# A change to a kernel

A Trainium2 kernel in raw Bass. Each change is traced through the code before it is run; then its result is given, and at the end why.

## The inputs

From the reference program:

~~~python
kernel_name = 'mk_perceiver_d1_seqx_r8_60ffd0'
~~~

The reference program's inputs, by name, type and shape:

~~~text
x: float32 [1, 128, 512]
ctx_4096: float32 [1, 2048, 512]
L0_xattn_Wq: float32 [1536, 512]
L0_xattn_Wk: float32 [384, 512]
L0_xattn_Wv: float32 [384, 512]
L0_xattn_Wo: float32 [512, 1536]
L0_attn_W_in: float32 [2048, 512]
L0_attn_conv_w: float32 [1024, 4]
L0_attn_conv_b: float32 [1024]
L0_attn_Wx: float32 [64, 1024]
L0_attn_dt_ln_w: float32 [32]
L0_attn_b_ln_w: float32 [16]
L0_attn_c_ln_w: float32 [16]
L0_attn_Wdt: float32 [1024, 32]
L0_attn_dt_bias: float32 [1024]
L0_attn_A: float32 [1024, 16]
L0_attn_D_param: float32 [1024]
L0_attn_W_out: float32 [512, 1024]
L0_ffn_gate_w: int32 [512, 1792]
L0_ffn_gate_z: int32 [4, 1792]
L0_ffn_gate_s: float32 [4, 1792]
L0_ffn_up_w: int32 [512, 1792]
L0_ffn_up_z: int32 [4, 1792]
L0_ffn_up_s: float32 [4, 1792]
L0_ffn_down_w: int32 [1792, 512]
L0_ffn_down_z: int32 [14, 512]
L0_ffn_down_s: float32 [14, 512]
~~~

## The kernel

This version passes the check below. Parts that the changes do not touch are left out, as marked.

~~~python
from contextlib import ExitStack
import concourse.bass as bass
from concourse import mybir
F32 = mybir.dt.float32
F32R = mybir.dt.float32r
I32 = mybir.dt.int32
ALU = mybir.AluOpType
ACT = mybir.ActivationFunctionType
AX_X = mybir.AxisListType.X
P = 128
T = 128
D = 512
KD = D // P
CTX = 2048
S = CTX + T
KV, G, HD = 4, 4, 96
HK = HD + 1
VW = HD + 2
CH = 256
NCH = 1 + CTX // CH
KT = S // P
NT = KV * KT
LAG = 4
NP = LAG + 1
DI = 1024
DT = DI // P
N = 16
R = 32
TAPS = 4
I = 1792
IT = I // P
GI = 4
ZC = 448
DVE_STEPS = ((2, 5, 8, 11, 14), (2, 5, 8, 11, 14), (2, 5, 8, 11, 14), (1, 3, 5, 7, 9, 11, 13, 15))
DT_B_C = ((0, R), (R, R + N), (R + N, R + 2 * N))
SCALE = float(HD) ** -0.5
LN_EPS = 1e-5
RMS_EPS = 1e-6
def chunk_cols(j):
    return (CTX, CTX + T) if j == 0 else ((j - 1) * CH, j * CH)
def build(nc, A, out):
    with ExitStack() as ctx:
        count = [0]
        def sem(name):
            return ctx.enter_context(nc.semaphore(name))
        def bank(name):
            return ctx.enter_context(nc.psum_tensor(name, [P, 512], F32))
        def at(offset, name, shape, dt=F32):
            with ExitStack() as hold:
                if offset:
                    count[0] += 1
                    hold.enter_context(nc.sbuf_tensor(f"skip{count[0]}", [P, offset // 4], F32))
                return hold.enter_context(nc.sbuf_tensor(name, shape, dt))
        class Row:
            def __init__(self, start):
                self.at = start
            def put(self, name, shape, dt=F32):
                n = 4
                for s in shape[1:]:
                    n *= s
                t = at(self.at, name, shape, dt)
                self.at += (n + 31) // 32 * 32
                return t
# ... lines 64 to 84 left out
        KH = keys.put("KH", [HK, KV, S], F32R)
        kl_at = keys.at
        KL = keys.put("KL", [HK, KV, S], F32R)
        vh_at = keys.at
        VH = keys.put("VH", [P, KV, KT, VW], F32R)
        vl_at = keys.at
        VL = keys.put("VL", [P, KV, KT, VW], F32R)
        q_at = keys.at
        QH = keys.put("QH", [HK, KV, G * T], F32R)
        QL = keys.put("QL", [HK, KV, G * T], F32R)
        r_at = keys.at
        proj = Row(r_at)
        WKH, WKL, WVH, WVL = [proj.put(n, [P, KD, KV * HD], F32R) for n in ("WKH", "WKL", "WVH", "WVL")]
        HH = [proj.put(f"HH{i}", [P, KD, CH], F32R) for i in range(2)]
        HL = [proj.put(f"HL{i}", [P, KD, CH], F32R) for i in range(2)]
# ... lines 100 to 102 left out
        PR = [att.put(f"PR{i}", [P, G * T]) for i in range(3)]
        PH = [att.put(f"PH{i}", [P, G * T], F32R) for i in range(NP)]
        PL = [att.put(f"PL{i}", [P, G * T], F32R) for i in range(NP)]
        WO = [att.put(f"WO{i}", [HD, G, D]) for i in range(2)]
# ... lines 107 to 110 left out
        ZB = D * 4
        z_b = [at(o, f"z_b{i}", [P, D], I32) for i, o in enumerate((q_at, q_at + 4 * ZB, vl_at, q_at + 5 * ZB, o_raw_at))]
        s_b = [at(o, f"s_b{i}", [P, D]) for i, o in enumerate((zs, zs + ZB, vl_at + ZB, vl_at, vl_at + 12 * ZB))]
        w_gate = at(k_at, "w_gate", [P, KD, I])
        w_up = at(kl_at, "w_up", [P, KD, I])
# ... lines 116 to 123 left out
        B_b = mam.put("B_b", [P, N, T])
        C_b = mam.put("C_b", [P, N, T])
        mid = mam.at
        dA = [mam.put(f"dA{i}", [P, N, T]) for i in range(2)]
# ... lines 128 to 132 left out
        dBu = [at(o, f"dBu{i}", [P, N, T]) for i, o in enumerate((vl_at, vl_at + 8192, q_at + 10240))]
        du = at(vl_at + 16384, "du", [P, DT, T])
        g_s = at(vl_at + 20480, "g_s", [P, DT, T])
        x_T = x_n[:, :].rearrange("p (k t) -> p k t", k=KD)
        small = Row(q_at + 2048)
# ... lines 138 to 143 left out
        ffn = Row(r_at)
        f_sig = [ffn.put(f"f_sig{i}", [P, GI * T]) for i in range(2)]
        h_T = ffn.put("h_T", [P, IT, T])
        y_out = ffn.put("y_out", [P, D])
        banks = [bank(f"bank{i}") for i in range(8)]
        aux = [[banks[4], banks[5]], [banks[6], banks[7]]]
        names = (
            "x_in wk_in wv_in wo_in0 wo_in1 wout_in winu_in wing_in wx_in par_in ctx_in0 ctx_in1 wq_in0 wq_in1 "
            "z_in0 z_in1 z_in2 wgate_in wup_in wdn_in out_done "
            "consts pads stat_ok rstd_ok xn_ok wk_split wv_split ctx_split wraw_free wq_free raw_free "
            "kv_filled kv_high kv_free aux_filled0 aux_filled1 aux_free0 aux_free1 q_high xT_copy xT_high wk_high tail_low "
            "proj_done q_ok max_ok negmax_ok s_filled exp_ok pl_pool pl_dve pv_ok head_done o_raw_ok sums_filled recip_ok x_acc ident_ok "
            "deq_sub deq_pool deq_dve nT_filled nT_act nT_dve u_filled g_filled conv_a conv_ok sil_a u_ok gsil_a gs_ok "
            "ssm_filled rms_ok spn_ok bc_split tr_filled dt_ok dt_one diag_ok delta_filled neg_ok nabs_ok dl_a delta_ok du_ok "
            "bb_filled bb_ok zero_ok dA_ok dBu_dve dBu_pool scan_ok yc_ok y_filled y2_ok y2_used x2_ok "
            "gu_filled fs_a h_part h_ok gu_free down_filled fin_ok act_seq dve_seq"
        ).split()
        q = {n: sem(n) for n in names}
        aux_filled = [q["aux_filled0"], q["aux_filled1"]]
        aux_free = [q["aux_free0"], q["aux_free1"]]
        aux_items = []
        step_extra = {}
        def add_aux(item):
            aux_items.append(item)
# ... lines 168 to 191 left out
        for half in range(2):
            add_aux(("pr", KV - 1, half))
        aux_index = {it: i for i, it in enumerate(aux_items)}
        def aux_of(item):
            i = aux_index[item]
            return i % 2, i // 2
        def projected(h):
            pair, k = aux_of(("pr", h, 1))
            return aux_filled[pair], k + 1
        def piece(kind, g, c):
            if kind == "down":
                return w_dn[:, g, :] if g < IT - 1 else w_dnx[:, 0, :]
            return (w_gate if kind == "gate" else w_up)[:, g, c * ZC:(c + 1) * ZC]
        units = [u for h in range(KV) for u in units_of(h)]
        owner = [h for h in range(KV) for _ in units_of(h)]
        def zeros_at(u):
            return z_b[u % 3 if u % 3 < 2 else (2, 3, 3, 4)[owner[u]]]
        def scales_at(u):
            return s_b[u % 3 if u % 3 < 2 else (2, 3, 3, 4)[owner[u]]]
        def scaled(u):
            kinds = [units[i][0] == "down" for i in range(u + 1)]
            if kinds[-1]:
                return q["deq_dve"], sum(kinds)
            return q["deq_pool"], len(kinds) - sum(kinds)
        def deq_at(s):
            h, t = s // KT, s % KT
            return int(1 <= h < KV and 6 <= t < (KT if h < KV - 1 else 14))
        def on_dve(s):
            h, t = s // KT, s % KT
            return t in DVE_STEPS[h]
        def low_part(s):
            n = sum(on_dve(i) for i in range(s + 1))
            return (q["pl_dve"], n) if on_dve(s) else (q["pl_pool"], s + 1 - n)
        def u_bank(i):
            return banks[(0, 1, 6, 7)[i // 2]]
        def bcast(k):
            return ((B_b if k < 4 else C_b)[:, 4 * (k % 4):4 * (k % 4) + 4, :],
                    banks[(0, 1, 4, 5)[k % 4]][:, :].rearrange("p (i t) -> p i t", i=4))
        block = ctx.enter_context(nc.Block())
        @block.sync
        def _(sp_q):
            def load(dst, src, s):
                sp_q.dma_start(dst, src).then_inc(q[s], 16)
            load(x_res[:], A["x"], "x_in")
            load(w_raw[0][:], A["wk"], "wk_in")
# ... lines 237 to 240 left out
            for j in range(1, NCH):
                if nq < KV:
                    if nq < 2:
                        sp_q.wait_ge(q["wraw_free"], nq + 1)
                    else:
                        sp_q.wait_ge(q["wq_free"], nq - 1)
                    load(w_raw[nq % 2][:], A["wq"][:, :, nq * G * HD:(nq + 1) * G * HD], f"wq_in{nq % 2}")
# ... lines 248 to 263 left out
            def load_unit():
                nonlocal unit
                if unit >= 3:
                    sp_q.wait_ge(*scaled(unit - 3))
                if zeros_at(unit) is z_b[4]:
                    sp_q.wait_ge(*projected(KV - 1))
                kind, g, c = units[unit]
                n = D if kind == "down" else ZC
                for dst, src in ((zeros_at(unit), A[kind + "_z"]), (scales_at(unit), A[kind + "_s"])):
                    load(dst[:, 0:n], src[g:g + 1, c * n:(c + 1) * n].to_broadcast([P, n]), f"z_in{unit % 3}")
                unit += 1
            for h in range(KV):
                sp_q.wait_ge(q["head_done"], h + 1)
                if h == KV - 1:
                    load(w_ing[:], A["w_in"][:, :, DI:2 * DI], "wing_in")
# ... lines 279 to 300 left out
        def _(pool):
            pool.memset(ident[:], 0.0).then_inc(q["zero_ok"], 1)
            pool.memset(eps[:, 0:1], LN_EPS)
            pool.memset(eps[:, 1:2], RMS_EPS)
            pool.memset(neg_max[:], 0.0)
            pool.memset(one[:], 1.0)
            pool.wait_ge(q["zero_ok"], 1)
            pool.affine_select(out=ident[:], in_=ident[:], compare_op=ALU.not_equal, fill=1.0, base=0,
                               pattern=[[-1, P]], channel_multiplier=1).then_inc(q["consts"], 1)
            for j in range(1, NCH):
                b = (j - 1) % 2
                pool.wait_ge(q[f"ctx_in{b}"], 16 * ((j - 1) // 2 + 1))
                if j >= 2:
                    pool.wait_ge(q["kv_filled"], kv_items_upto(j - 2))
                pool.tensor_scalar(HH[j % 2][:], c_raw[b][:], 1.0, None, ALU.mult).then_inc(q["ctx_split"], 1)
                pool.wait_ge(q["ctx_split"], 2 * j - 1)
                pool.tensor_tensor(HL[j % 2][:], c_raw[b][:], HH[j % 2][:].bitcast(F32),
                                   ALU.subtract).then_inc(q["ctx_split"], 1)
                pool.wait_ge(q["ctx_split"], 2 * j)
                pool.sem_inc(q["raw_free"], 1)
                if j == 1:
                    for m, (cells, value) in enumerate(((KH[HD:HK, :, :], 1.0), (KL[HD:HK, :, :], 0.0),
                                                        (QL[HD:HK, :, :], 0.0), (VH[:, :, :, HD:VW], 1.0),
                                                        (VL[:, :, :, HD:VW], 0.0))):
                        pool.memset(cells.bitcast(F32), value).then_inc(q["pads"], 1)
                        pool.wait_ge(q["pads"], m + 1)
            unit = 0
            def scale_unit():
                nonlocal unit
                kind, g, c = units[unit]
                if kind != "down":
                    pool.wait_ge(q["deq_sub"], unit + 1)
                    w = piece(kind, g, c)
                    pool.tensor_tensor(w, w, scales_at(unit)[:, 0:ZC], ALU.mult).then_inc(q["deq_pool"], 1)
                unit += 1
            for s in range(NT):
                if not on_dve(s):
                    pool.wait_ge(q["exp_ok"], s + 1)
                    if s >= NP:
                        pool.wait_ge(q["pv_ok"], s - LAG)
                    pool.tensor_tensor(PL[s % NP][:], PR[s % 3][:], PH[s % NP][:].bitcast(F32),
                                       ALU.subtract).then_inc(q["pl_pool"], 1)
                for _ in range(deq_at(s)):
                    scale_unit()
            while unit < len(units):
                scale_unit()
            pool.wait_ge(q["delta_ok"], 2)
            for b in range(2):
                last = pool.memset(dA[b][:, :, 0:1], 0.0)
            last.then_inc(q["zero_ok"], 1)
            pool.wait_ge(q["bb_ok"], 4)
            pool.wait_ge(q["du_ok"], 2)
            for i in range(1, DT):
                if i >= 3:
                    pool.wait_ge(q["y_filled"], i - 2)
                pool.tensor_tensor(dBu[i % 3][:], B_b[:], du[:, i:i + 1, :].to_broadcast([P, N, T]),
                                   ALU.mult).then_inc(q["dBu_pool"], 1)
        @block.scalar
        def _(act):
            def rstd(src, dst, e, scale=1.0):
                act.activation(dst, src, ACT.Ln, bias=e, scale=scale).then_inc(q["act_seq"], 1)
                seq[0] += 1
                act.wait_ge(q["act_seq"], seq[0])
                return act.activation(dst, dst, ACT.Exp, scale=-0.5)
            seq = [0]
            def chain(ins):
                ins.then_inc(q["act_seq"], 1)
                seq[0] += 1
                act.wait_ge(q["act_seq"], seq[0])
            def take_nT(k):
                act.wait_ge(q["nT_filled"], 2 * k)
                act.activation(x_T[:, 0:KD // 2, :], banks[4][:, 0:2 * T].rearrange("p (k t) -> p k t", k=2),
                               ACT.Copy).then_inc(q["nT_act"], 1)
            act.preload_act_table_set("natural_log_exp_and_others")
            act.wait_ge(q["consts"], 1)
            act.wait_ge(q["stat_ok"], 1)
            rstd(stats[:, 7:8], norm[:, 0:1], eps[:, 0:1]).then_inc(q["rstd_ok"], 1)
            def evac_aux(item):
                pair, k = aux_of(item)
                act.wait_ge(aux_filled[pair], k + 1)
                src = aux[pair][0]
                if item[0] == "xT":
                    v = src[:, :].rearrange("p (k t) -> p k t", k=KD)
                    act.activation(HH[0][:, :, 0:T], v, ACT.Copy).then_inc(q["xT_high"], 1)
                    act.wait_ge(q["tail_low"], 1)
                    act.activation(x_nT[:], v, ACT.Copy).then_inc(q["xT_copy"], 1)
                elif item[0] == "q":
                    act.activation(QH[0:HD, item[1], :], src[0:HD, :], ACT.Copy).then_inc(q["q_high"], 1)
                elif item[0] == "nm":
                    act.activation(QH[HD:HK, item[1], :], src[HD:HK, :], ACT.Copy).then_inc(aux_free[pair], 1)
            act.wait_ge(q["wk_in"], 16)
            for half in range(2):
                k = slice(KD // 2 * half, KD // 2 * (half + 1))
                act.activation(WKH[:, k, :], w_raw[0][:, k, :], ACT.Copy).then_inc(q["wk_high"], 1)
            evac_aux(("xT",))
            n = 0
            for j in range(NCH):
                lo, hi = chunk_cols(j)
                for part in range(kv_parts(j)):
# ... lines 400 to 405 left out
                    else:
                        v = src[:, 0:KV * HD].rearrange("p (h d) -> p h d", h=KV)
                        act.activation(VH[:, :, lo // P + part - 2, 0:HD], v, ACT.Copy).then_inc(q["kv_high"], 1)
                    n += 1
                for item in pre[j]:
                    if item[0] in ("q", "nm"):
                        evac_aux(item)
            for s in range(NT + LAG):
# ... lines 414 to 424 left out
                if s >= LAG and (s - LAG) % KT == KT - 1:
                    hd = (s - LAG) // KT
                    act.wait_ge(q["head_done"], hd + 1)
                    if hd >= 1:
                        act.wait_ge(*projected(hd - 1))
                    act.activation(o_raw[:], banks[2][0:HK, :], ACT.Copy).then_inc(q["o_raw_ok"], 1)
                for item in step_extra[s]:
                    if item[0] == "nm":
# ... lines 433 to 439 left out
            take_nT(1)
            def sigmoid(dst, src):
                chain(act.activation(dst, src, ACT.Exp, scale=-1.0))
                chain(act.activation(dst, dst, ACT.Ln, bias=1.0))
                return act.activation(dst, dst, ACT.Exp, scale=-1.0)
# ... lines 445 to 450 left out
            def gate_sigmoid(half):
                act.wait_ge(q["g_filled"], half + 1)
                sigmoid(g_s[:, 4 * half:4 * half + 4, :],
                        banks[2 + half][:, :].rearrange("p (i t) -> p i t", i=4)).then_inc(q["gsil_a"], 1)
            for half in range(2):
                sl = slice(4 * half, 4 * half + 4)
                act.wait_ge(q["conv_ok"], 4 * (half + 1))
                sigmoid(sig[:, sl, :], u_c[:, sl, :]).then_inc(q["sil_a"], 1)
            gate_sigmoid(0)
            act.wait_ge(q["ssm_filled"], 1)
            for a, (lo, hi) in enumerate(DT_B_C):
                last = act.activation(sq[:, lo:hi], banks[4][:, lo:hi], ACT.Square, scale=(hi - lo) ** -0.5,
                                      accum_out=norm[:, 2 + a:3 + a])
# ... lines 464 to 466 left out
            act.wait_ge(q["tr_filled"], 1)
            act.activation(dt_t[0:R, :], banks[5][0:R, 0:T], ACT.Copy).then_inc(q["dt_ok"], 1)
            gate_sigmoid(1)
            for half in range(2):
                sl = slice(4 * half, 4 * half + 4)
                act.wait_ge(q["nabs_ok"], half + 1)
                chain(act.activation(sig[:, sl, :], sig[:, sl, :], ACT.Exp))
                act.activation(sig[:, sl, :], sig[:, sl, :], ACT.Ln, bias=1.0).then_inc(q["dl_a"], 1)
            act.wait_ge(q["delta_ok"], 2)
            act.wait_ge(q["zero_ok"], 2)
            for i in range(DT):
                if i >= 2:
                    act.wait_ge(q["scan_ok"], i - 1)
                for m in range(N):
                    last = act.activation(dA[i % 2][:, m, 1:T], delta[:, i, 1:T], ACT.Exp, scale=a_par[:, i, m:m + 1])
                    if (m + 1) % (N // 2) == 0:
                        last.then_inc(q["dA_ok"], 1)
            act.wait_ge(q["stat_ok"], 3)
            rstd(stats[:, 7:8], norm[:, 0:1], eps[:, 0:1]).then_inc(q["rstd_ok"], 1)
            take_nT(2)
            for m in range(ffn_groups()):
                n = min(GI, IT - GI * m) * T
                act.wait_ge(q["gu_filled"], m + 1)
                if m >= 2:
# ... lines 491 to 493 left out
        def _(dve):
            seq = [0]
            def chain(ins):
                ins.then_inc(q["dve_seq"], 1)
                seq[0] += 1
                dve.wait_ge(q["dve_seq"], seq[0])
            def norm_rows(k):
                chain(dve.bn_stats(stats[:, 0:6], x_res[:]))
                dve.bn_aggr(stats[:, 6:8], stats[:, 0:6]).then_inc(q["stat_ok"], 1)
                dve.wait_ge(q["stat_ok"], k + 1)
                dve.wait_ge(q["rstd_ok"], k + 1)
                for half in range(2):
                    c = slice(half * D // 2, (half + 1) * D // 2)
                    dve.tensor_scalar(x_n[:, c], x_res[:, c], stats[:, 6:7], norm[:, 0:1],
                                      ALU.subtract, ALU.mult).then_inc(q["xn_ok"], 1)
            def take_nT(k):
                dve.wait_ge(q["nT_filled"], 2 * k)
                dve.tensor_copy(x_T[:, KD // 2:, :], banks[5][:, 0:2 * T].rearrange("p (k t) -> p k t",
                                                                                    k=2)).then_inc(q["nT_dve"], 1)
# ... lines 513 to 516 left out
            def wk_low(half):
                k = slice(KD // 2 * half, KD // 2 * (half + 1))
                dve.wait_ge(q["wk_high"], half + 1)
                dve.tensor_tensor(WKL[:, k, :], w_raw[0][:, k, :], WKH[:, k, :].bitcast(F32),
                                  ALU.subtract).then_inc(q["wk_split"], 1)
# ... lines 522 to 536 left out
            def take_aux(item):
# ... lines 538 to 544 left out
                if item[0] == "pr":
                    for m, bk in enumerate((a, b)):
                        dve.scalar_tensor_tensor(x_res[:], bk[:, :], r_sum[:, 2 * item[2] + m:2 * item[2] + m + 1],
                                                 x_res[:], ALU.mult, ALU.add).then_inc(q["x_acc"], 1)
                        dve.wait_ge(q["x_acc"], G * item[1] + 2 * item[2] + m + 1)
                    dve.sem_inc(aux_free[pair], 1)
# ... lines 551 to 555 left out
                elif item[0] == "mx":
                    _, h, j = item
                    lo, hi = chunk_cols(j)
                    w = hi - lo
                    for m, bk in enumerate((a, b)):
                        last = dve.tensor_reduce(part_max[:, 2 * m:2 * m + 2, j],
                                                 bk[:, 0:2 * w].rearrange("p (g t) -> p g t", g=2), AX_X, ALU.max)
                    last.then_inc(aux_free[pair], 1)
                    if j == NCH - 1:
                        dve.wait_ge(aux_free[pair], k + 1)
                        dve.tensor_reduce(neg_max[:, HD + G * h:HD + G * (h + 1)], part_max[:], AX_X, ALU.max,
                                          negate=True).then_inc(q["max_ok"], 1)
                        dve.wait_ge(q["max_ok"], h + 1)
            unit = 0
            def take_bcast(k):
                dve.wait_ge(q["bb_filled"], k + 1)
                dst, src = bcast(k)
                dve.tensor_copy(dst, src).then_inc(q["bb_ok"], 1)
            def zero_unit():
                nonlocal unit
                kind, g, c = units[unit]
                h = owner[unit]
                loads = h + 1 if (kind, g) != ("down", IT - 1) else KV + 1
                dve.wait_ge(q[{"gate": "wgate_in", "up": "wup_in", "down": "wdn_in"}[kind]], 16 * loads)
                dve.wait_ge(q[f"z_in{unit % 3}"], 32 * (unit // 3 + 1))
                w = piece(kind, g, c)
                n = D if kind == "down" else ZC
                dve.tensor_tensor(w, w.bitcast(I32), zeros_at(unit)[:, 0:n], ALU.subtract).then_inc(q["deq_sub"], 1)
                if kind == "down":
                    dve.wait_ge(q["deq_sub"], unit + 1)
                    dve.tensor_tensor(w, w, scales_at(unit)[:], ALU.mult).then_inc(q["deq_dve"], 1)
                unit += 1
            n = 0
            for j in range(NCH):
                lo, hi = chunk_cols(j)
                for part in range(kv_parts(j)):
                    dve.wait_ge(q["kv_high"], n + 1)
                    src = banks[n % 4]
                    if part < 2:
                        for (dst, v), (high, _) in zip(key_moves(KL, src, part, lo, hi), key_moves(KH, src, part, lo, hi)):
                            last = dve.tensor_tensor(dst, v, high.bitcast(F32), ALU.subtract)
                        last.then_inc(q["kv_free"], 1)
                    else:
                        v = src[:, 0:KV * HD].rearrange("p (h d) -> p h d", h=KV)
                        kt = lo // P + part - 2
                        dve.tensor_tensor(VL[:, :, kt, 0:HD], v, VH[:, :, kt, 0:HD].bitcast(F32),
                                          ALU.subtract).then_inc(q["kv_free"], 1)
# ... lines 603 to 626 left out
            for p in range(DT // 2):
                dve.wait_ge(q["conv_a"], p + 1)
                former = seq[0]
                for shift in range(1, TAPS):
                    for i in (2 * p, 2 * p + 1):
                        if shift > 1:
                            former += 1
                            dve.wait_ge(q["dve_seq"], former)
                        src = u_bank(i)
                        tap = dve.scalar_tensor_tensor(
                            u_c[:, i, shift:T], src[:, (i % 2) * T:(i % 2 + 1) * T - shift],
                            conv_w[:, i, TAPS - 1 - shift:TAPS - shift], u_c[:, i, shift:T], ALU.mult, ALU.add)
                        if shift < TAPS - 1:
                            tap.then_inc(q["dve_seq"], 1)
                            seq[0] += 1
                        else:
                            tap.then_inc(q["conv_ok"], 1)
            zero_unit()
            for half in range(2):
                sl = slice(4 * half, 4 * half + 4)
                dve.wait_ge(q["sil_a"], half + 1)
                dve.tensor_tensor(u_c[:, sl, :], u_c[:, sl, :], sig[:, sl, :], ALU.mult).then_inc(q["u_ok"], 1)
                zero_unit()
            zero_unit()
            dve.wait_ge(q["rms_ok"], 1)
            for a, (lo, hi) in enumerate(DT_B_C):
                dve.scalar_tensor_tensor(sp[:, lo:hi], banks[4][:, lo:hi], norm[:, 2 + a:3 + a], ln_b[:, lo:hi],
                                         ALU.mult, ALU.mult).then_inc(q["spn_ok"], 1)
            dve.wait_ge(q["spn_ok"], 3)
            chain(dve.tensor_copy(sp_h[:], sp[:, R:]))
            dve.tensor_tensor(sp_l[:], sp[:, R:], sp_h[:].bitcast(F32), ALU.subtract).then_inc(q["bc_split"], 1)
            for half in range(2):
                sl = slice(4 * half, 4 * half + 4)
                zero_unit()
                dve.wait_ge(q["delta_filled"], half + 1)
                z = banks[6 + half][:, :].rearrange("p (i t) -> p i t", i=4)
                dve.tensor_scalar(sig[:, sl, :], z, -1.0, None, ALU.mult).then_inc(q["neg_ok"], 1)
                dve.wait_ge(q["neg_ok"], half + 1)
                dve.tensor_tensor(sig[:, sl, :], sig[:, sl, :], z, ALU.min).then_inc(q["nabs_ok"], 1)
            take_bcast(0)
            zero_unit()
            zero_unit()
            for half in range(2):
                sl = slice(4 * half, 4 * half + 4)
                dve.wait_ge(q["dl_a"], half + 1)
                z = banks[6 + half][:, :].rearrange("p (i t) -> p i t", i=4)
                dve.scalar_tensor_tensor(delta[:, sl, :], z, 0.0, sig[:, sl, :], ALU.max, ALU.add).then_inc(q["delta_ok"], 1)
            for half in range(2):
                sl = slice(4 * half, 4 * half + 4)
                dve.wait_ge(q["delta_ok"], half + 1)
                dve.tensor_tensor(du[:, sl, :], delta[:, sl, :], u_c[:, sl, :], ALU.mult).then_inc(q["du_ok"], 1)
            for k in (1, 2, 3):
                take_bcast(k)
            dve.wait_ge(q["du_ok"], 1)
            dve.wait_ge(q["bb_ok"], 4)
            dve.tensor_tensor(dBu[0][:], B_b[:], du[:, 0:1, :].to_broadcast([P, N, T]),
                              ALU.mult).then_inc(q["dBu_dve"], 1)
            take_bcast(4)
            take_bcast(5)
            def gate_out(i):
                dve.wait_ge(q["y_filled"], i + 1)
                if i >= 2:
                    dve.wait_ge(q["y2_used"], i - 1)
                dve.tensor_tensor(y2[i % 2][:], banks[6 + i % 2][:, 0:T], g_s[:, i, :], ALU.mult).then_inc(q["y2_ok"], 1)
            def scan(i, part, parts):
                n = slice(part * N // parts, (part + 1) * N // parts)
                flat = dBu[i % 3][:, n, :].rearrange("p n t -> p (n t)")
                dve.wait_ge(q["dA_ok"], 2 * i + 2 * (part + 1) // parts)
                dve.tensor_tensor_scan(flat, dA[i % 2][:, n, :].rearrange("p n t -> p (n t)"), flat, 0.0,
                                       ALU.mult, ALU.add).then_inc(q["scan_ok"], 1)
            def times_c(i, part, parts):
                n = slice(part * N // parts, (part + 1) * N // parts)
                dve.wait_ge(q["scan_ok"], i + part + 1)
                dve.tensor_tensor(dBu[i % 3][:, n, :], dBu[i % 3][:, n, :], C_b[:, n, :], ALU.mult).then_inc(q["yc_ok"], 1)
            dve.wait_ge(q["dBu_dve"], 1)
            scan(0, 0, 1)
            take_bcast(6)
            take_bcast(7)
            dve.wait_ge(q["bb_ok"], 8)
            times_c(0, 0, 1)
            dve.wait_ge(q["gsil_a"], 2)
            for half in range(2):
                sl = slice(4 * half, 4 * half + 4)
                dve.tensor_tensor(g_s[:, sl, :], g_s[:, sl, :], banks[2 + half][:, :].rearrange("p (i t) -> p i t", i=4),
                                  ALU.mult).then_inc(q["gs_ok"], 1)
            dve.wait_ge(q["gs_ok"], 2)
            for i in range(1, DT - 1):
                dve.wait_ge(q["dBu_pool"], i)
                scan(i, 0, 1)
                times_c(i, 0, 1)
                gate_out(i - 1)
            dve.wait_ge(q["dBu_pool"], DT - 1)
            for part in range(2):
                scan(DT - 1, part, 2)
                times_c(DT - 1, part, 2)
                if part == 0:
                    gate_out(DT - 2)
            gate_out(DT - 1)
            dve.wait_ge(q["y2_used"], DT)
            chain(dve.tensor_tensor(x_res[:], banks[2][:, :], x_res[:], ALU.add))
            norm_rows(2)
            take_nT(2)
            while unit < len(units):
                zero_unit()
            for m in range(ffn_groups()):
                n = min(GI, IT - GI * m) * T
                dve.wait_ge(q["fs_a"], m + 1)
                hs = h_T[:, GI * m:GI * m + n // T, :].rearrange("p i t -> p (i t)")
                chain(dve.tensor_tensor(f_sig[m % 2][:, 0:n], banks[2 * (m % 2)][:, 0:n], f_sig[m % 2][:, 0:n], ALU.mult))
                dve.tensor_tensor(hs, banks[2 * (m % 2) + 1][:, 0:n], f_sig[m % 2][:, 0:n],
                                  ALU.mult).then_inc(q["h_part"], 1)
            dve.wait_ge(q["down_filled"], 1)
            dve.tensor_tensor(y_out[:], banks[5][:, :], x_res[:], ALU.add).then_inc(q["fin_ok"], 1)
        @block.tensor
        def _(pe):
            def mm3(dst, wh, wl, xh, xl, start, stop):
                pe.matmul(dst, wh, xh, start=start, stop=False)
                pe.matmul(dst, wh, xl, start=False, stop=False)
                return pe.matmul(dst, wl, xh, start=False, stop=stop)
# ... lines 746 to 863 left out
                        pe.sem_inc(q["head_done"], 1)
            start_aux(("pr", KV - 1, 0))
            start_aux(("pr", KV - 1, 1))
            def transposes(k):
                for k4 in range(KD):
                    pe.wait_ge(q["xn_ok"], 2 * k + 1 + k4 // 2)
                    last = pe.transpose(banks[4 + k4 // 2][:, k4 % 2 * T:(k4 % 2 + 1) * T],
                                        x_n[:, k4 * P:(k4 + 1) * P], ident[:])
                    if k4 % 2 == 1:
                        last.then_inc(q["nT_filled"], 1)
            def half_ready(k, k4):
                pe.wait_ge(q[("nT_act", "nT_dve")[k4 // 2]], k)
# ... lines 876 to 899 left out
                    if half == 1:
                        last.then_inc(q["ssm_filled"], 1)
            pe.wait_ge(q["spn_ok"], 1)
            pe.transpose(banks[5][0:R, 0:T], sp[:, 0:R], ident[:]).then_inc(q["tr_filled"], 1)
            def broadcast(k):
                if k >= 4:
                    pe.wait_ge(q["bb_ok"], k - 3)
                for m in range(4):
                    n = 4 * k + m
                    dst = banks[(0, 1, 4, 5)[k % 4]][:, m * T:(m + 1) * T]
                    pe.matmul(dst, sp_h[:, n:n + 1].to_broadcast([P, P]), ident_r[:], start=True, stop=False)
                    last = pe.matmul(dst, sp_l[:, n:n + 1].to_broadcast([P, P]), ident_r[:], start=False, stop=True)
                last.then_inc(q["bb_filled"], 1)
            pe.wait_ge(q["dt_ok"], 1)
            pe.wait_ge(q["dt_one"], 1)
# ... lines 915 to 923 left out
            def mamba_out(i):
                pe.wait_ge(q["y2_ok"], i + 1)
                if i == 0:
                    pe.wait_ge(q["gs_ok"], 2)
                    pe.wait_ge(q["wout_in"], 16)
                last = pe.matmul(banks[2][:, :], y2[i % 2][:], w_out[:, i, :], start=(i == 0), stop=(i == DT - 1))
                last.then_inc(q["y2_used"], 1)
            pe.wait_ge(q["delta_ok"], 2)
            pe.wait_ge(q["diag_ok"], 1)
            for i in range(DT):
                pe.wait_ge(q["yc_ok"], i + 1)
                if i >= 2:
                    pe.wait_ge(q["y2_ok"], i - 1)
                pe.matmul(banks[6 + i % 2][:, 0:T], d_diag[:, i, :], u_c[:, i, :], start=True, stop=False)
                for m in range(N):
                    if i == DT - 1 and m == N // 2:
                        pe.wait_ge(q["yc_ok"], DT + 1)
                    last = pe.matmul(banks[6 + i % 2][:, 0:T], ident[:], dBu[i % 3][:, m, :],
                                     start=False, stop=(m == N - 1))
                last.then_inc(q["y_filled"], 1)
                if i >= 1:
                    mamba_out(i - 1)
            mamba_out(DT - 1)
            def down(m):
                pe.wait_ge(q["h_part"], m + 1)
                pe.wait_ge(*scaled(units.index(("down", min(GI * m + GI, IT) - 1, 0))))
                for i in range(GI * m, min(GI * m + GI, IT)):
                    w = w_dn[:, i, :] if i < IT - 1 else w_dnx[:, 0, :]
                    last = pe.matmul(banks[5][:, :], h_T[:, i, :], w, start=(i == 0), stop=(i == IT - 1))
                if m == ffn_groups() - 1:
                    last.then_inc(q["down_filled"], 1)
            transposes(2)
            pe.wait_ge(*scaled(max(i for i, u in enumerate(units) if u[0] != "down")))
            for m in range(ffn_groups()):
                if m >= 2:
                    pe.wait_ge(q["h_part"], m - 1)
                for side, w in enumerate((w_gate, w_up)):
                    for c in range(min(GI, IT - GI * m)):
                        i = GI * m + c
                        for k4 in range(KD):
                            if m == side == c == 0:
                                half_ready(2, k4)
                            last = pe.matmul(banks[2 * (m % 2) + side][:, c * T:(c + 1) * T],
                                             w[:, k4, i * P:(i + 1) * P], x_T[:, k4, :],
                                             start=(k4 == 0), stop=(k4 == KD - 1))
                last.then_inc(q["gu_filled"], 1)
                if m >= 1:
                    down(m - 1)
            down(ffn_groups() - 1)
def ffn_groups():
    return (IT + GI - 1) // GI
def kv_parts(j):
    return 3 if j == 0 else 2 + CH // P
def key_moves(dst, src, part, lo, hi):
    w = hi - lo
    if part == 0:
        moves = [(dst[0:HD, 0:2, lo:hi], src[0:HD, 0:2 * w].rearrange("p (h t) -> p h t", h=2))]
    else:
        moves = [(dst[0:HD, 2, lo:hi], src[0:HD, 0:w])]
    third = HD // (KV - 1)
    for m in range(2 - part):
        tile = 2 * part + m
        moves.append((dst[tile * third:(tile + 1) * third, KV - 1, lo:hi], src[HD:P, m * w:(m + 1) * w]))
    return moves
def kv_items_upto(j):
    return sum(kv_parts(i) for i in range(j + 1))
def down_tiles(h):
    lo = (h * KT * VW) // D
    hi = ((h + 1) * KT * VW) // D
    return lo, (IT if h == KV - 1 else hi)
def units_of(h):
    u = [(k, h, c) for k in ("gate", "up") for c in range(I // ZC)]
    lo, hi = down_tiles(h)
    return u + [("down", i, 0) for i in range(lo, hi)]
def kernel(**inputs):
# ... lines 999 to 1001 left out
    def rows(a, parts=P):
        return np.ascontiguousarray(a.reshape(-1, parts, a.shape[-1]).transpose(1, 0, 2))
# ... lines 1004 to 1036 left out
    for name, a in data.items():
        a = np.ascontiguousarray(a)
        arrays["in_" + name] = a
        aps[name] = nc.dram_tensor("in_" + name, a.shape, mybir.dt.from_np(a.dtype), kind="ExternalInput").ap()
    out = nc.dram_tensor("y", (T, D), F32, kind="ExternalOutput").ap()
# ... lines 1042 to 1045 left out
~~~

## The check

Each version is built for the chip and then run in the instruction-level simulator with its race detector on. The run must end, and the outputs must be finite and agree with the reference within bounds. A version can fail by a data race, a semaphore race, a deadlock, NaN or inf, wrong values, a read of memory that it has not written, or a refusal by the build. The simulator fills memory that was never written with NaN and refuses most reads of bytes that still belong to an earlier tile.

## Change 1, to the kernel above

~~~diff
--- before.py
+++ after.py
@@ -32,6 +32,7 @@
 GI = 4
 ZC = 448
 DVE_STEPS = ((2, 5, 8, 11, 14), (2, 5, 8, 11, 14), (2, 5, 8, 11, 14), (1, 3, 5, 7, 9, 11, 13, 15))
+LATE = 7
 DT_B_C = ((0, R), (R, R + N), (R + N, R + 2 * N))
 SCALE = float(HD) ** -0.5
 LN_EPS = 1e-5
@@ -155,7 +156,7 @@
             "proj_done q_ok max_ok negmax_ok s_filled exp_ok pl_pool pl_dve pv_ok head_done o_raw_ok sums_filled recip_ok x_acc ident_ok "
             "deq_sub deq_pool deq_dve nT_filled nT_act nT_dve u_filled g_filled conv_a conv_ok sil_a u_ok gsil_a gs_ok "
             "ssm_filled rms_ok spn_ok bc_split tr_filled dt_ok dt_one diag_ok delta_filled neg_ok nabs_ok dl_a delta_ok du_ok "
-            "bb_filled bb_ok zero_ok dA_ok dBu_dve dBu_pool scan_ok yc_ok y_filled y2_ok y2_used x2_ok "
+            "bb_filled bb_act bb_dve zero_ok dA_ok dBu_dve dBu_pool scan_ok yc_ok y_filled y2_ok y2_used x2_ok "
             "gu_filled fs_a h_part h_ok gu_free down_filled fin_ok act_seq dve_seq"
         ).split()
         q = {n: sem(n) for n in names}
@@ -208,11 +209,12 @@
             return z_b[u % 3 if u % 3 < 2 else (2, 3, 3, 4)[owner[u]]]
         def scales_at(u):
             return s_b[u % 3 if u % 3 < 2 else (2, 3, 3, 4)[owner[u]]]
+        def scaled_by_dve(u):
+            kind, _, c = units[u]
+            return kind == "down" or (owner[u] == KV - 2 and c % 2 == 1)
         def scaled(u):
-            kinds = [units[i][0] == "down" for i in range(u + 1)]
-            if kinds[-1]:
-                return q["deq_dve"], sum(kinds)
-            return q["deq_pool"], len(kinds) - sum(kinds)
+            n = sum(scaled_by_dve(i) for i in range(u + 1))
+            return (q["deq_dve"], n) if scaled_by_dve(u) else (q["deq_pool"], u + 1 - n)
         def deq_at(s):
             h, t = s // KT, s % KT
             return int(1 <= h < KV and 6 <= t < (KT if h < KV - 1 else 14))
@@ -227,6 +229,8 @@
         def bcast(k):
             return ((B_b if k < 4 else C_b)[:, 4 * (k % 4):4 * (k % 4) + 4, :],
                     banks[(0, 1, 4, 5)[k % 4]][:, :].rearrange("p (i t) -> p i t", i=4))
+        def parts_before(i):
+            return i + (i > 0)
         block = ctx.enter_context(nc.Block())
         @block.sync
         def _(sp_q):
@@ -328,7 +332,7 @@
             def scale_unit():
                 nonlocal unit
                 kind, g, c = units[unit]
-                if kind != "down":
+                if not scaled_by_dve(unit):
                     pool.wait_ge(q["deq_sub"], unit + 1)
                     w = piece(kind, g, c)
                     pool.tensor_tensor(w, w, scales_at(unit)[:, 0:ZC], ALU.mult).then_inc(q["deq_pool"], 1)
@@ -342,19 +346,25 @@
                                        ALU.subtract).then_inc(q["pl_pool"], 1)
                 for _ in range(deq_at(s)):
                     scale_unit()
-            while unit < len(units):
+            pool.wait_ge(q["head_done"], KV)
+            pool.memset(dA[0][:, :, 0:1], 0.0).then_inc(q["zero_ok"], 1)
+            while unit < len(units) - LATE:
                 scale_unit()
             pool.wait_ge(q["delta_ok"], 2)
-            for b in range(2):
-                last = pool.memset(dA[b][:, :, 0:1], 0.0)
-            last.then_inc(q["zero_ok"], 1)
-            pool.wait_ge(q["bb_ok"], 4)
+            pool.memset(dA[1][:, :, 0:1], 0.0).then_inc(q["zero_ok"], 1)
+            pool.wait_ge(q["bb_act"], 3)
+            pool.wait_ge(q["du_ok"], 1)
+            pool.tensor_tensor(dBu[0][:, N // 2:, :], B_b[:, N // 2:, :], du[:, 0:1, :].to_broadcast([P, N // 2, T]),
+                               ALU.mult).then_inc(q["dBu_pool"], 1)
+            pool.wait_ge(q["bb_dve"], 1)
             pool.wait_ge(q["du_ok"], 2)
             for i in range(1, DT):
                 if i >= 3:
                     pool.wait_ge(q["y_filled"], i - 2)
                 pool.tensor_tensor(dBu[i % 3][:], B_b[:], du[:, i:i + 1, :].to_broadcast([P, N, T]),
                                    ALU.mult).then_inc(q["dBu_pool"], 1)
+            while unit < len(units):
+                scale_unit()
         @block.scalar
         def _(act):
             def rstd(src, dst, e, scale=1.0):
@@ -472,11 +482,16 @@
                 act.wait_ge(q["nabs_ok"], half + 1)
                 chain(act.activation(sig[:, sl, :], sig[:, sl, :], ACT.Exp))
                 act.activation(sig[:, sl, :], sig[:, sl, :], ACT.Ln, bias=1.0).then_inc(q["dl_a"], 1)
-            act.wait_ge(q["delta_ok"], 2)
-            act.wait_ge(q["zero_ok"], 2)
+            for k in range(1, 4):
+                act.wait_ge(q["bb_filled"], k + 1)
+                dst, src = bcast(k)
+                act.activation(dst, src, ACT.Copy).then_inc(q["bb_act"], 1)
             for i in range(DT):
+                if i < 2:
+                    act.wait_ge(q["zero_ok"], 1 + 1 + i)
+                    act.wait_ge(q["delta_ok"], 1 + i)
                 if i >= 2:
-                    act.wait_ge(q["scan_ok"], i - 1)
+                    act.wait_ge(q["scan_ok"], parts_before(i - 1))
                 for m in range(N):
                     last = act.activation(dA[i % 2][:, m, 1:T], delta[:, i, 1:T], ACT.Exp, scale=a_par[:, i, m:m + 1])
                     if (m + 1) % (N // 2) == 0:
@@ -567,10 +582,15 @@
                                           negate=True).then_inc(q["max_ok"], 1)
                         dve.wait_ge(q["max_ok"], h + 1)
             unit = 0
+            def gate(half):
+                sl = slice(4 * half, 4 * half + 4)
+                dve.wait_ge(q["gsil_a"], half + 1)
+                dve.tensor_tensor(g_s[:, sl, :], g_s[:, sl, :], banks[2 + half][:, :].rearrange("p (i t) -> p i t", i=4),
+                                  ALU.mult).then_inc(q["gs_ok"], 1)
             def take_bcast(k):
                 dve.wait_ge(q["bb_filled"], k + 1)
                 dst, src = bcast(k)
-                dve.tensor_copy(dst, src).then_inc(q["bb_ok"], 1)
+                dve.tensor_copy(dst, src).then_inc(q["bb_dve"], 1)
             def zero_unit():
                 nonlocal unit
                 kind, g, c = units[unit]
@@ -581,9 +601,9 @@
                 w = piece(kind, g, c)
                 n = D if kind == "down" else ZC
                 dve.tensor_tensor(w, w.bitcast(I32), zeros_at(unit)[:, 0:n], ALU.subtract).then_inc(q["deq_sub"], 1)
-                if kind == "down":
+                if scaled_by_dve(unit):
                     dve.wait_ge(q["deq_sub"], unit + 1)
-                    dve.tensor_tensor(w, w, scales_at(unit)[:], ALU.mult).then_inc(q["deq_dve"], 1)
+                    dve.tensor_tensor(w, w, scales_at(unit)[:, 0:n], ALU.mult).then_inc(q["deq_dve"], 1)
                 unit += 1
             n = 0
             for j in range(NCH):
@@ -648,6 +668,7 @@
                 dve.tensor_tensor(u_c[:, sl, :], u_c[:, sl, :], sig[:, sl, :], ALU.mult).then_inc(q["u_ok"], 1)
                 zero_unit()
             zero_unit()
+            gate(0)
             dve.wait_ge(q["rms_ok"], 1)
             for a, (lo, hi) in enumerate(DT_B_C):
                 dve.scalar_tensor_tensor(sp[:, lo:hi], banks[4][:, lo:hi], norm[:, 2 + a:3 + a], ln_b[:, lo:hi],
@@ -663,26 +684,20 @@
                 dve.tensor_scalar(sig[:, sl, :], z, -1.0, None, ALU.mult).then_inc(q["neg_ok"], 1)
                 dve.wait_ge(q["neg_ok"], half + 1)
                 dve.tensor_tensor(sig[:, sl, :], sig[:, sl, :], z, ALU.min).then_inc(q["nabs_ok"], 1)
+            gate(1)
             take_bcast(0)
-            zero_unit()
-            zero_unit()
             for half in range(2):
                 sl = slice(4 * half, 4 * half + 4)
                 dve.wait_ge(q["dl_a"], half + 1)
                 z = banks[6 + half][:, :].rearrange("p (i t) -> p i t", i=4)
                 dve.scalar_tensor_tensor(delta[:, sl, :], z, 0.0, sig[:, sl, :], ALU.max, ALU.add).then_inc(q["delta_ok"], 1)
-            for half in range(2):
-                sl = slice(4 * half, 4 * half + 4)
                 dve.wait_ge(q["delta_ok"], half + 1)
                 dve.tensor_tensor(du[:, sl, :], delta[:, sl, :], u_c[:, sl, :], ALU.mult).then_inc(q["du_ok"], 1)
-            for k in (1, 2, 3):
-                take_bcast(k)
+            dve.wait_ge(q["bb_act"], 1)
+            dve.wait_ge(q["bb_dve"], 1)
             dve.wait_ge(q["du_ok"], 1)
-            dve.wait_ge(q["bb_ok"], 4)
-            dve.tensor_tensor(dBu[0][:], B_b[:], du[:, 0:1, :].to_broadcast([P, N, T]),
+            dve.tensor_tensor(dBu[0][:, 0:N // 2, :], B_b[:, 0:N // 2, :], du[:, 0:1, :].to_broadcast([P, N // 2, T]),
                               ALU.mult).then_inc(q["dBu_dve"], 1)
-            take_bcast(4)
-            take_bcast(5)
             def gate_out(i):
                 dve.wait_ge(q["y_filled"], i + 1)
                 if i >= 2:
@@ -696,26 +711,26 @@
                                        ALU.mult, ALU.add).then_inc(q["scan_ok"], 1)
             def times_c(i, part, parts):
                 n = slice(part * N // parts, (part + 1) * N // parts)
-                dve.wait_ge(q["scan_ok"], i + part + 1)
+                dve.wait_ge(q["scan_ok"], parts_before(i) + part + 1)
                 dve.tensor_tensor(dBu[i % 3][:, n, :], dBu[i % 3][:, n, :], C_b[:, n, :], ALU.mult).then_inc(q["yc_ok"], 1)
+            take_bcast(4)
+            take_bcast(5)
             dve.wait_ge(q["dBu_dve"], 1)
-            scan(0, 0, 1)
+            scan(0, 0, 2)
             take_bcast(6)
             take_bcast(7)
-            dve.wait_ge(q["bb_ok"], 8)
-            times_c(0, 0, 1)
-            dve.wait_ge(q["gsil_a"], 2)
-            for half in range(2):
-                sl = slice(4 * half, 4 * half + 4)
-                dve.tensor_tensor(g_s[:, sl, :], g_s[:, sl, :], banks[2 + half][:, :].rearrange("p (i t) -> p i t", i=4),
-                                  ALU.mult).then_inc(q["gs_ok"], 1)
+            dve.wait_ge(q["dBu_pool"], 1)
+            scan(0, 1, 2)
+            dve.wait_ge(q["bb_dve"], 5)
+            times_c(0, 0, 2)
+            times_c(0, 1, 2)
             dve.wait_ge(q["gs_ok"], 2)
             for i in range(1, DT - 1):
-                dve.wait_ge(q["dBu_pool"], i)
+                dve.wait_ge(q["dBu_pool"], i + 1)
                 scan(i, 0, 1)
                 times_c(i, 0, 1)
                 gate_out(i - 1)
-            dve.wait_ge(q["dBu_pool"], DT - 1)
+            dve.wait_ge(q["dBu_pool"], DT)
             for part in range(2):
                 scan(DT - 1, part, 2)
                 times_c(DT - 1, part, 2)
@@ -903,7 +918,7 @@
             pe.transpose(banks[5][0:R, 0:T], sp[:, 0:R], ident[:]).then_inc(q["tr_filled"], 1)
             def broadcast(k):
                 if k >= 4:
-                    pe.wait_ge(q["bb_ok"], k - 3)
+                    pe.wait_ge(*((q["bb_dve"], 1) if k == 4 else (q["bb_act"], k - 4)))
                 for m in range(4):
                     n = 4 * k + m
                     dst = banks[(0, 1, 4, 5)[k % 4]][:, m * T:(m + 1) * T]
@@ -931,13 +946,13 @@
             pe.wait_ge(q["delta_ok"], 2)
             pe.wait_ge(q["diag_ok"], 1)
             for i in range(DT):
-                pe.wait_ge(q["yc_ok"], i + 1)
+                pe.wait_ge(q["yc_ok"], parts_before(i) + 1)
                 if i >= 2:
                     pe.wait_ge(q["y2_ok"], i - 1)
                 pe.matmul(banks[6 + i % 2][:, 0:T], d_diag[:, i, :], u_c[:, i, :], start=True, stop=False)
                 for m in range(N):
-                    if i == DT - 1 and m == N // 2:
-                        pe.wait_ge(q["yc_ok"], DT + 1)
+                    if i in (0, DT - 1) and m == N // 2:
+                        pe.wait_ge(q["yc_ok"], parts_before(i) + 2)
                     last = pe.matmul(banks[6 + i % 2][:, 0:T], ident[:], dBu[i % 3][:, m, :],
                                      start=False, stop=(m == N - 1))
                 last.then_inc(q["y_filled"], 1)
@@ -953,11 +968,11 @@
                 if m == ffn_groups() - 1:
                     last.then_inc(q["down_filled"], 1)
             transposes(2)
-            pe.wait_ge(*scaled(max(i for i, u in enumerate(units) if u[0] != "down")))
             for m in range(ffn_groups()):
                 if m >= 2:
                     pe.wait_ge(q["h_part"], m - 1)
-                for side, w in enumerate((w_gate, w_up)):
+                for side, (w, kind) in enumerate(((w_gate, "gate"), (w_up, "up"))):
+                    pe.wait_ge(*scaled(units.index((kind, KD - 1, (min(GI * m + GI, IT) * P - 1) // ZC))))
                     for c in range(min(GI, IT - GI * m)):
                         i = GI * m + c
                         for k4 in range(KD):
~~~

### Trace

1. The hunks, in order:
 - The `LATE = 7` constant is added.
 - Semaphore `bb_ok` is replaced by `bb_act` and `bb_dve`.
 - `scaled_by_dve` and a new `scaled` are added, along with `parts_before`.
 - Pool: `scale_unit` uses a new test, the dA memsets are split, the upper half of dBu[0] moves here, and late units follow dBu.
 - Scalar: it copies broadcasts 1 to 3 into B_b and gets new waits before dA.
 - DVE: `gate(half)` moves earlier, `take_bcast` increments `bb_dve`, and odd columns of head 2 are scaled here. Two `zero_unit` calls go, du is interleaved with delta, dBu[0] takes the low half, and scan 0 has two parts.
 - PE: the waits of `broadcast`, the `yc_ok` waits, and per-group weight waits change.

2. Unit numbering. `down_tiles` uses KT*VW = 1666. The bounds are 0..3, 3..6, 6..9, 9..14, so the heads own 11, 11, 11, 13 units, 46 in total. Head 3 owns units 33..45: gate 33..36, up 37..40, down 41..45. `len(units) - LATE` = 39, so Pool defers units 39 and 40 (up, c=2 and 3) and skips 41..45.

3. Can Pool starve before `zero_ok` 3? It needs `deq_sub` 39 for unit 38. The old loop needed `deq_sub` 41 before its memset, which DVE had to supply before its scans. Two `zero_unit` calls are removed, leaving at least 39. Unit 39 is zeroed at the latest by the final `while`, whose loads need `scaled(36)`, done by Pool before dBu. Unit 42's load needs `scaled(39)`: Pool reaches it after dBu 7, which needs only `y_filled` 5. Whether sync has a Mamba load queued behind that load lies in omitted lines.

4. Counts of `scaled`. Units 23, 25, 27, 29 (owner 2, odd c) now increment `deq_dve` in `zero_unit`; Pool skips the same units. The function counts DVE units up to u, otherwise `u + 1 - n`, which matches both queues. The scale slice became `[:, 0:n]`, so 448 fits both operands. The product waits `deq_sub` unit+1, covering the in-place read after write.

5. Does PE see DVE-scaled columns? PE waits for `(kind, 3, c)`, all Pool units. Pool's unit 33 needs `deq_sub` 34. DVE zeroes unit 32 only after its scale load, which sync issued after `scaled(29)`, that is after `deq_dve` for unit 29. So the chain is explicit. Columns: m=0 gives 511//448 = 1, m=1 gives 1023//448 = 2, m=2 gives 1535//448 = 3, m=3 gives 1791//448 = 3. The highest column read is covered each time, and earlier ones come from lower unit numbers.

6. Reuse of scale buffers against dBu[0]. s_b[3] is at vl_at, used by units 23, 26, 29, 32. Pool reads it for 26, closed through the load of 29; the others are read by DVE itself. Units 39 and 40 occupy z_b/s_b 0 and 1, at q_at, q_at+8192, zs and zs+2048. Units 42 and 43 sat in the same slots during Mamba before. dBu[2] starts at q_at+10240, exactly where z_b[1] ends.

7. Broadcasts. B_b rows 0..3 come from DVE (k=0), 4..15 from Scalar (k=1..3). DVE's low half waits `bb_act` 1 and `bb_dve` 1. Pool's upper half waits `bb_act` 3 and `du_ok` 1; its full products also wait `bb_dve` 1 and `du_ok` 2. PE's k=4 reuses bank 0 after `bb_dve` 1; k=5, 6, 7 reuse banks 1, 4, 5 after `bb_act` 1, 2, 3. DVE reads k=4..7 after `bb_filled`, so no bank is shared by Scalar and DVE at once. C_b ends with `bb_dve` 5, which `times_c` waits for. Scalar may read PSUM and write fp32 SBUF.

8. Is there a cycle among the moved gates? `gate(0)` needs `gsil_a` 1, which Scalar raises before its `ssm_filled` wait. `gate(1)` needs `gsil_a` 2, raised after `dt_ok` and before the `nabs_ok` waits. Neither needs DVE work placed after the gate. Banks 2 and 3 are overwritten only after `gs_ok` 2 in `mamba_out`. Scalar's broadcasts 1..3 do not need DVE beyond `nabs_ok`; PE reaches k=4 and DVE supplies `bb_dve` 1 before its `dl_a` waits.

9. Scan counts. Scan 0 has two parts, `dA_ok` 1 then 2. `times_c(0,0,2)` waits `scan_ok` 1, `times_c(0,1,2)` waits 2. For i=1, `parts_before` is 2 and the wait is 3; for i=7 the waits are 9 and 10. Scalar at i=2 waits `scan_ok` 2, both halves of dA[0]; at i=7 it waits 7, scan 5. Pool's dBu i=3 waits `y_filled` 1 for slot 0.
 The upper half starts at n=8, t=0, where dA is zero, so starting from 0.0 gives the same result as the unsplit scan.

10. `yc_ok` on PE: i=0 waits 1, and 2 at m=8; i=1 waits 3; i=4 waits 6; i=7 waits 9, then 10 at m=8. DVE posts 2, 3, 6, 9, 10 at those points. `dBu_pool`: the half gives 1, i gives i+1, and the final wait is DT = 8.

11. `zero_ok`: ident 1, dA[0] 2, dA[1] 3. Scalar i=0 waits 2 with `delta_ok` 1, and reads delta tile 0 in the first half. i=1 waits 3 and `delta_ok` 2. Does any tensor alive after `head_done` 4 share dA[0]? Formerly both memsets and the first Exp waited `delta_ok` 2. `mid = mam.at` precedes dA and its use is omitted; sig, read by DVE for the second delta half, could lie there. The WO used by the last projection also has an unseen start relative to dA. Printed lines show neither overlap; the separate wait kept for dA[1] fits an overlay on dA[1] only.

12. Pool now waits `head_done` 4 before its remaining units. Attention already runs `scale_unit` 30 times (11+11+8). A DVE unit inside attention past 35 would need Pool's 33, but the shared `deq_at` schedule bounds Pool at 30 and the old totals leave about three units afterwards. The omitted part holds DVE's exact count; nothing printed makes a cycle.

13. Weighing: all counts, banks and reuse chains close. The riskiest access is the early write of dA[0], by Pool's memset after `head_done` KV and Scalar's Exp after `delta_ok` 1. No printed line gives it a conflicting owner, and `zero_ok` 2 orders memset against Exp. If it failed, a data race there would come first. The forecast is a pass, with that overlay as the main doubt.

Verdict before the run: it passes the check (chance of passing: 66 in 100).

### Result

The version passed the check.

## Why change 1 passed

A near version deadlocked:

~~~text
DeadlockException: Deadlock detected!
simulate(): machine quiescent with 43 timeline(s) still parked — deadlock:
  core 0 I-1106: parked on SemWait { wait: SyncWait { sync_type: semaphore, id: 190, ant_name: Some("zero_ok"), wait_mode: sem_ge_imm, wait_value: Some(3), wait_reg: None }, receive_overhead_ns: 4 }
  core 0 I-1886: parked on SemWait { wait: SyncWait { sync_type: semaphore, id: 193, ant_name: Some("dBu_pool"), wait_mode: sem_ge_imm, wait_value: Some(1), wait_reg: None }, receive_overhead_ns: 11 }
[cut]
~~~

From that version to this one:

~~~diff
--- before.py
+++ after.py
@@ -668,4 +668,5 @@
                 dve.tensor_tensor(u_c[:, sl, :], u_c[:, sl, :], sig[:, sl, :], ALU.mult).then_inc(q["u_ok"], 1)
                 zero_unit()
+            zero_unit()
             gate(0)
             dve.wait_ge(q["rms_ok"], 1)
@@ -678,6 +679,5 @@
             for half in range(2):
                 sl = slice(4 * half, 4 * half + 4)
-                if half == 0:
-                    zero_unit()
+                zero_unit()
                 dve.wait_ge(q["delta_filled"], half + 1)
                 z = banks[6 + half][:, :].rearrange("p (i t) -> p i t", i=4)
~~~

The tightest place is Pool's `while unit < len(units) - LATE`. It stands before the second `zero_ok` increment for dA and before Pool's half of `dBu[0]`. With 46 units and `LATE` 7 it runs through unit 38, a Pool unit that waits for `deq_sub` 39.

DVE must therefore issue 39 `zero_unit` calls before it waits `dBu_pool` 1. After the convolution this version makes 1 + 2 + 1 + 2 = 6 of them. The `zero_unit()` in front of `gate(0)` and the unconditional one in the `delta_filled` loop belong to those six.

The near version lacks one of each, so it makes 4. The message fits exactly. One queue, likely Scalar, is parked on `zero_ok` 3, which only Pool's `dA[1]` memset supplies. Another, likely DVE, is parked on `dBu_pool` 1, which only Pool's half product supplies. Pool, whose line is cut, is likely still waiting for `deq_sub`, and DVE's remaining `zero_unit` calls lie beyond its own wait.

The rule comes from the code: each engine meets its waits in program order, so the subtractions that Pool needs must precede DVE's wait on Pool. The old kernel needed 41 calls before its scans. The change removes two and asks for 39, so it still closes. The run shows no conflict from the early `dA[0]` memset.

On a chip. No chip run of this version is shown, and a pass in the simulator leaves that open.

The trace in hindsight. The forecast was right. Step 3 decided it: "It needs `deq_sub` 39 for unit 38", and 41 less the two removed calls leaves "at least 39". The near run bounds this from the other side: two calls fewer is too few, so the total is 39 or 40.

Step 6 is false where it says s_b[3] is "used by units 23, 26, 29, 32": head 1's units 11, 14, 17 and 20 use it too. They come earlier, so its conclusion stands.

Steps 11 and 12 rested on left-out lines (the placement of `mid` and `sig`, DVE's count in attention), and so did step 3's doubt about queued loads. The pass settles these for the checker. The closing step named the `dA[0]` overlay as riskiest, but the near fault lay in step 3's count.

To carry over. When a producer's calls are removed or moved and a consumer's loop is shortened by a constant, count the calls issued before the producer first waits on that consumer, and compare with the last unit the consumer handles before it signals.
